# Filler matmuls that keep the tensor engine busy before the first scores, in the first attention steps and at the two GELU steps

A Trainium2 kernel in raw Bass, reviewed for correctness before it was run.

## The reference

~~~python
import numpy as np
import jax
import jax.numpy as jnp
def _softmax(x, axis=-1):
    return jax.nn.softmax(x, axis=axis)
def _gelu(x):
    return jax.nn.gelu(x, approximate=True)
def _silu(x):
    return jax.nn.silu(x)
def _sigmoid(x):
    return jax.nn.sigmoid(x)
def _layernorm(x, axis=-1, eps=1e-05):
    m = jnp.mean(x, axis=axis, keepdims=True)
    v = jnp.var(x, axis=axis, keepdims=True)
    return (x - m) / jnp.sqrt(v + eps)
def _scatter_add(tgt, idx, src, axis=0):
    return tgt.at[idx].add(src)
def _segment_sum(src, seg, n):
    return jax.ops.segment_sum(src, seg, n)
kernel_name = 'mk_recurrent_d1_jaxref_r8_1de646'
def setup_inputs(seed: int=0):
    np.random.seed(seed)
    _w = jnp.asarray
    def _L0_attn_setup():
        import jax, jax.numpy as jnp
        import numpy as np
        import math
        B, S, D, H = (4, 256, 128, 16)
        DK = D // H
        key = jax.random.key(seed)
        ks = jax.random.split(key, 5)
        scale = 1.0 / math.sqrt(D)
        return {'x': jax.random.normal(ks[0], (B, S, D), dtype=jnp.float32), 'Wv': jax.random.normal(ks[1], (D, D), dtype=jnp.float32) * scale, 'bv': jax.random.normal(ks[2], (D,), dtype=jnp.float32) * scale, 'Wo': jax.random.normal(ks[3], (D, D), dtype=jnp.float32) * scale, 'bo': jax.random.normal(ks[4], (D,), dtype=jnp.float32) * scale}
    _L0_attn_in = _L0_attn_setup()
    def _L0_ffn_setup():
        import jax, jax.numpy as jnp
        import numpy as np
        E = 8
        TOP_K = 2
        LN_EPS = 1e-05
        def _layernorm(x, g, b):
            mu = jnp.mean(x, axis=-1, keepdims=True)
            var = jnp.var(x, axis=-1, keepdims=True)
            return (x - mu) * jax.lax.rsqrt(var + LN_EPS) * g + b
        key = jax.random.key(seed)
        ks = jax.random.split(key, 4)
        B, T, H, HF = (4, 256, 128, 256)
        s_in = 1.0 / np.sqrt(H)
        s_hid = 1.0 / np.sqrt(HF)
        return {'x': jax.random.normal(ks[0], (B, T, H), dtype=jnp.float32), 'ln_g': jnp.ones((H,), dtype=jnp.float32), 'ln_b': jnp.zeros((H,), dtype=jnp.float32), 'rW': jax.random.normal(ks[1], (H, E), dtype=jnp.float32) * s_in, 'rb': jnp.zeros((E,), dtype=jnp.float32), 'W1': jax.random.normal(ks[2], (E, H, HF), dtype=jnp.float32) * s_in, 'b1': jnp.zeros((E, HF), dtype=jnp.float32), 'W2': jax.random.normal(ks[3], (E, HF, H), dtype=jnp.float32) * s_hid, 'b2': jnp.zeros((E, H), dtype=jnp.float32)}
    _L0_ffn_in = _L0_ffn_setup()
    _d = {'L0_attn_x': _L0_attn_in['x'], 'L0_attn_Wv': _L0_attn_in['Wv'], 'L0_attn_bv': _L0_attn_in['bv'], 'L0_attn_Wo': _L0_attn_in['Wo'], 'L0_attn_bo': _L0_attn_in['bo'], 'L0_ffn_ln_g': _L0_ffn_in['ln_g'], 'L0_ffn_ln_b': _L0_ffn_in['ln_b'], 'L0_ffn_rW': _L0_ffn_in['rW'], 'L0_ffn_rb': _L0_ffn_in['rb'], 'L0_ffn_W1': _L0_ffn_in['W1'], 'L0_ffn_b1': _L0_ffn_in['b1'], 'L0_ffn_W2': _L0_ffn_in['W2'], 'L0_ffn_b2': _L0_ffn_in['b2']}
    _x0 = _d['L0_attn_x']
    _d['L0_attn_x'] = jax.random.normal(jax.random.fold_in(jax.random.key(seed), 1), (4, 1024, 128), dtype=_x0.dtype)
    del _x0
    return _d
def reference(L0_attn_x, L0_attn_Wv, L0_attn_bv, L0_attn_Wo, L0_attn_bo, L0_ffn_ln_g, L0_ffn_ln_b, L0_ffn_rW, L0_ffn_rb, L0_ffn_W1, L0_ffn_b1, L0_ffn_W2, L0_ffn_b2):
    def _L0_attn_ref(x, Wv, bv, Wo, bo):
        import jax, jax.numpy as jnp
        import numpy as np
        import math
        B, S, D, H = (4, 256, 128, 16)
        DK = D // H
        b, s, d = x.shape
        h, dk = (H, DK)
        p = jnp.einsum('bsd,ed->bse', x, Wv) + bv
        p = p.reshape(b, s, h, dk).transpose(0, 2, 1, 3)
        q = k = v = p
        scores = jnp.einsum('bhqd,bhkd->bhqk', q, k) / math.sqrt(dk)
        attn = jax.nn.softmax(scores, axis=-1)
        out = jnp.einsum('bhqk,bhkd->bhqd', attn, v)
        out = out.reshape(b, s, h * dk)
        return jnp.einsum('bsd,ed->bse', out, Wo) + bo
    def _L0_ffn_ref(x, ln_g, ln_b, rW, rb, W1, b1, W2, b2):
        import jax, jax.numpy as jnp
        import numpy as np
        E = 8
        TOP_K = 2
        LN_EPS = 1e-05
        def _layernorm(x, g, b):
            mu = jnp.mean(x, axis=-1, keepdims=True)
            var = jnp.var(x, axis=-1, keepdims=True)
            return (x - mu) * jax.lax.rsqrt(var + LN_EPS) * g + b
        z = _layernorm(x, ln_g, ln_b)
        logits = jnp.einsum('bth,he->bte', z, rW) + rb
        probs = jax.nn.softmax(logits, axis=-1)
        topv, topi = jax.lax.top_k(probs, TOP_K)
        mask = jnp.sum(jax.nn.one_hot(topi, E, dtype=probs.dtype) * topv[..., None], axis=-2)
        denom = jnp.maximum(jnp.sum(mask, axis=-1, keepdims=True), 1e-08)
        w = mask / denom
        hid = jax.nn.gelu(jnp.einsum('bth,ehf->btef', z, W1) + b1, approximate=False)
        outs = jnp.einsum('btef,efh->bteh', hid, W2) + b2
        mixed = jnp.sum(outs * w[..., None], axis=2)
        return x + mixed
    x = L0_attn_x
    xn = _layernorm(x, axis=-1)
    s = _L0_attn_ref(xn, L0_attn_Wv, L0_attn_bv, L0_attn_Wo, L0_attn_bo)
    g = _silu(_L0_ffn_ref(xn, L0_ffn_ln_g, L0_ffn_ln_b, L0_ffn_rW, L0_ffn_rb, L0_ffn_W1, L0_ffn_b1, L0_ffn_W2, L0_ffn_b2))
    x = x + s * g
    return x
_drawn_inputs = setup_inputs
def setup_inputs(seed=0):
    import zlib
    import numpy as np
    out = dict(_drawn_inputs(seed))
    spreads = {'L0_ffn_ln_g': (1.0, 0.2),
     'L0_ffn_ln_b': (0.0, 0.1),
     'L0_ffn_rb': (0.0, 0.1),
     'L0_ffn_b1': (0.0, 0.292),
     'L0_ffn_b2': (0.0, 0.1)}
    factors = {}
    for name, (base, spread) in spreads.items():
        noise = np.random.default_rng([zlib.crc32(name.encode()), seed]).standard_normal(out[name].shape)
        drawn = base * np.exp(spread * noise) if base else spread * noise
        out[name] = jnp.asarray(drawn.astype(out[name].dtype))
    for name, factor in factors.items():
        out[name] = (out[name] * factor).astype(out[name].dtype)
    return out
~~~

## The kernel before

This version passed the check below.

Parts that the change does not touch are left out, as marked.

~~~python
from contextlib import ExitStack
import concourse.bass as bass
import numpy as np
from concourse import mybir
F32 = mybir.dt.float32
F32R = mybir.dt.float32r
BF16 = mybir.dt.bfloat16
I32 = mybir.dt.int32
U32 = mybir.dt.uint32
ALU = mybir.AluOpType
ACT = mybir.ActivationFunctionType
X = mybir.AxisListType.X
P = 128
B, S, D = 4, 1024, 128
H = 16
DK = D // H
N = B * S
NT = N // P
BLK = 512
NB = N // BLK
TB = BLK // P
E = 8
HF = 256
FC = HF // P
EPS = 1e-5
HG = H // 4
KT = S // P
QH = S // BLK
NU = B * HG
US = QH * KT
STEPS = NU * US
QR = D // DK
RH = S // QR
UT = 4 * RH // P
HR = RH // QH
assert HR == 32
PARTS = 2
EARLY_PARTS = 4
PROWS = 3 * DK
MPARTS = 2
KROWS = PROWS + MPARTS
VW = DK + 1
VPAD = H * VW + 32 - VW
SCALE = float(DK) ** -0.5
N2_LIMIT = 400.0
M2_LIMIT = float(np.float32(0.99 * N2_LIMIT / (D + 1) / 2))
M2_LIMIT_BITS = int(np.float32(M2_LIMIT).view(np.int32))
CREDIT = 2
ES = 4
PART_LOADS = 4 * 4
EXACT_LAST = PART_LOADS + 2 * 4
KQ_LOADS = 4 * 2
HI_ROW, LO_ROW, M_ROW = DK, 2 * DK, 4 * DK
HEAD_ROWS = M_ROW + MPARTS
SPARE_ROW = HEAD_ROWS
X_CHUNKS = ((0, 4), (4, 4), (8, 8), (16, 8), (24, 8))
NORMS = ((0, 8), (8, 8), (16, 16))
WARM = 4
EARLY = NB // B
TW = D + E
PT_RING = 4
VLAG = 2
HALVES = 2
HT = NT // HALVES
SLOTS = HT * 2 + E
QUADS = SLOTS // 4
HALF_ROWS = SLOTS * P
GELU_QUADS = 2
ROW_RING = 6
LOAD_TILES = 2
ROW_LOADS = ROW_RING // LOAD_TILES
W1W = HF + FC
W2W = FC * D + D
RANK_AT = ((6, 6, 7, 7, 8, 8), (17, 18, 19, 20, 22, 23))
COUNT_AT = (11, 24)
ASSIGN_AT = ((11, 12, 12, 13, 14), (25, 26, 27, 28, 30))
SCALE_Z_AT = ((9, 10, 10, 11), (18, 20, 22, 23))
EXP_AT = (14, 21)
WEIGH_AT = ((15, 15, 16), (31, 32, 33))
BIAS_AT = 22
COPY_HI_AT = 14
BIAS_COLS = 4
NORM_AT = 27
ZERO_AT = 8
SCALE_W1_AT = (27, 28, 29, 30)
SCATTER_AT = (15, 36)
MOE_AT = 41
MOE_STEP = 1.19
LOAD_LAG = 5
PLACE_AT = (59, 82)
BURST = 6
SILU_TILES = 4
SILUS = NT // SILU_TILES
CONSTS = 8
def timetable():
    uses = {}
    for n in range(NU - 1):
        uses[US * (n + 1) + 3] = [("turn", n)]
        uses[US * (n + 1) + 5] = [("project", n)]
    at = {}
    def place(what, earliest):
        g = int(earliest)
        while g in uses:
            g += 1
        uses[g] = [what]
        at[what] = g
        return g
    def both(kind, q, t):
        for i in range(4):
            t = max(t, place((kind, q, i), t) + 1 - MOE_STEP) + MOE_STEP
        return t
    def burst(first, t):
        g = int(t) + 2
        while g in uses:
            g += 1
        downs = [("down", first + i // 4, i % 4) for i in range(8)]
        uses[g] = downs[:BURST]
        at.update({what: g for what in uses[g]})
        t = g + 3
        for what in downs[BURST:]:
            t = max(t, place(what, t) + 1 - MOE_STEP) + MOE_STEP
        return g, t
    for h in range(HALVES):
        place(("count", h), COUNT_AT[h])
    for part in range(E * FC // BIAS_COLS):
        place(("bias", part), BIAS_AT + part)
    for g in range(EARLY, NB):
        place(("norm", g), NORM_AT + (g - EARLY) * 3 // 2)
    t = MOE_AT
    for k in range(QUADS):
        t = both("up", k, t)
    first, t = burst(0, t)
    gelu = [first]
    t = both("up", QUADS, t)
    t = both("up", QUADS + 1, t)
    for k in range(2, QUADS):
        t = both("down", k, t)
        t = both("up", QUADS + k, t)
    second, t = burst(QUADS, t)
    gelu.append(second)
    for k in range(2, QUADS):
        t = both("down", QUADS + k, t)
    uses[STEPS + 3] = [("turn", NU - 1)]
    uses[STEPS + 5] = [("project", NU - 1)]
    order = {}
    for g in sorted(uses):
        for what in uses[g]:
            order[what] = len(order)
    load = [at["down", (h + 1) * QUADS - 1, 3] + LOAD_LAG for h in range(HALVES)]
    return uses, at, order, gelu, load
USES, AT, ORDER, GELU_AT, LOAD_AT = timetable()
TURN_Z_AT = [AT["up", q, 0] - 1 for q in range(HALVES * QUADS)]
COMBINE_AT = [[g + 2 + i * 3 // 4 for i in range(HT)] for g in LOAD_AT]
SILU_AT = [COMBINE_AT[c * SILU_TILES // HT][c * SILU_TILES % HT + SILU_TILES - 1] + 2 for c in range(SILUS)]
GATE_AT = [g + 1 for g in SILU_AT]
Y_AT = {n: max(GATE_AT[n * UT // SILU_TILES] + 1 + n * UT % SILU_TILES, US * (n + 1) + 6) for n in range(NU)}
def build(nc, x, Wv, bv, Wo, bo, ln_g, ln_b, rW, rb, W1, b1, W2, b2, out):
    ctx = ExitStack()
    with ctx:
        def sb(name, shape, dt=F32):
            return ctx.enter_context(nc.sbuf_tensor(name, shape, dt))
        def sem(name):
            return ctx.enter_context(nc.semaphore(name))
        x_tok = sb("x_tok", [P, NT, D])
        xn_tok = sb("xn_tok", [P, NT, D])
        s_tok = sb("s_tok", [P, NT, D])
        pre = sb("pre", [P, QUADS, 4 * HF])
        v_tok = sb("v_tok", [P, NT, VPAD])
        exps = sb("exps", [P, ES, 4, BLK])
        k_ring = sb("k_ring", [P, 2, S], F32R)
        q_ring = sb("q_ring", [P, 2, S], F32R)
        w1_ring = sb("w1_ring", [P, 2, 4, W1W])
        w2_ring = sb("w2_ring", [P, 2, 4, W2W])
        z_ring = sb("z_ring", [P, 2, BLK])
# ... lines 175 to 181 left out
        act_dummy = sb("act_dummy", [1, 1])
        ident = sb("ident", [P, P])
        ones = sb("ones", [1, 1])
        head_sel = sb("head_sel", [P, H], BF16)
# ... lines 186 to 233 left out
        past = pre[:, 2, 0:SLOTS * E].rearrange("p (s e) -> p s e", e=E)
        def routing(quad, first, count):
            return pre[:, quad, first * HT * E:(first + count) * HT * E].rearrange("p (t e) -> p t e", e=E)
        lg = routing(4, 0, 1)
        ex = routing(4, 1, 1)
# ... lines 239 to 251 left out
        pair = [ctx.enter_context(nc.psum_tensor(f"pair{i}", [P, 2, BLK], F32)) for i in range(3)]
        bank_v = ctx.enter_context(nc.psum_tensor("bank_v", [P, BLK], F32))
        bank_f = ctx.enter_context(nc.psum_tensor("bank_f", [P, BLK], F32))
# ... lines 255 to 257 left out
        p_dram = nc.dram_tensor("p_dram", [H, HEAD_ROWS + 1, N], F32)
        w1_dram = nc.dram_tensor("w1_dram", [E, P, W1W], F32)
        w2_dram = nc.dram_tensor("w2_dram", [E, P, W2W], F32)
        z_dram = [nc.dram_tensor(f"z_dram{h}", [HALF_ROWS, D], F32) for h in range(HALVES)]
        place_dram = [nc.dram_tensor(f"place_dram{h}", [HALF_ROWS, 1], I32) for h in range(HALVES)]
        o_dram = nc.dram_tensor("o_dram", [2 * N + HALVES * HALF_ROWS, D], F32)
# ... lines 264 to 288 left out
        n2_mm = sem("n2_mm")
        n2_copied = sem("n2_copied")
        parts_ready = sem("parts_ready")
        parts_stored = [sem(f"parts_stored{i}") for i in range(2)]
# ... lines 293 to 357 left out
        def _(sp):
            def load_x(c):
                first, count = X_CHUNKS[c]
                sp.dma_start(x_tok[:, first:first + count, :], x_v[:, first:first + count, :]).then_inc(x_in[c], 16)
            load_x(0)
            sp.dma_start(wv_sb, Wv).then_inc(wv_in, 16)
# ... lines 364 to 366 left out
            R = E * FC
# ... lines 368 to 408 left out
            def load_unit(n):
                if n >= 2:
                    sp.wait_ge(pv_done, (n - 1) * US)
                if n == HG:
                    sp.wait_ge(hi_copied, 32)
                    for i in range(2):
                        sp.wait_ge(m_kept[1 + i], (NB - EARLY) // 2 * 16)
                load_keys(n)
                load_queries(n)
            for g in range(NB):
                tokens = slice(g * BLK, (g + 1) * BLK)
                sp.wait_ge(parts_ready, g + 1)
                hi_rows = (0, HI_ROW, LO_ROW + DK) if g < EARLY else (HI_ROW,)
                for row in hi_rows:
                    sp.dma_start(p_dram[:, row:row + DK, tokens], p_hi[:, g % 2, :]).then_inc(parts_stored[g % 2], 16)
                sp.dma_start(p_dram[:, LO_ROW:LO_ROW + DK, tokens], p_lo[:, g % 2, :]).then_inc(parts_stored[g % 2], 16)
                if g == EARLY:
                    for e in range(EARLY):
                        sp.wait_ge(n2_copied, e + 1)
                        sp.dma_start(p_dram[:, M_ROW, e * BLK:(e + 1) * BLK], m_blk[:, e, :]).then_inc(m_kept[0], 16)
                    for e in range(EARLY):
                        sp.wait_ge(parts_stored[e], stored(e))
                    sp.wait_ge(ring_cleared, 1)
                    load_keys(0)
                    sp.wait_ge(m_kept[0], 16 * EARLY)
                    sp.wait_ge(m_zeroed, 32)
                    load_queries(0)
# ... lines 436 to 520 left out
            for g in range(STEPS + 1):
# ... lines 522 to 524 left out
                if g == COPY_HI_AT:
                    for row in (0, LO_ROW + DK):
                        sp.dma_start(p_dram[:, row:row + DK, EARLY * BLK:], p_dram[:, HI_ROW:HI_ROW + DK, EARLY * BLK:]).then_inc(hi_copied, 16)
                if g == SCALE_W1_AT[-1] + 1:
                    sp.wait_ge(w1_scaled, 1)
                    sp.dma_start(w1_dram[:, :, 0:HF].rearrange("e p f -> p e f"), w1_stage).then_inc(w1_kept, 16)
                    sp.dma_start(w1_dram[:, :, HF:W1W].rearrange("e p c -> p e c"),
                                 b1p[:, :].rearrange("p (e c) -> p e c", c=FC)).then_inc(w1_kept, 16)
                for e in range(EARLY, NB):
                    if g == AT["norm", e] + 1:
                        store_norms(e)
# ... lines 536 to 561 left out
        def _(pool):
            pool.memset(ident[:, :], 0.0).then_inc(pool_chain, 1)
            pool.memset(head_sel[:, :], 0.5).then_inc(pool_chain, 1)
            pool.memset(before[:, :, :], 1.0).then_inc(pool_chain, 1)
            pool.memset(earlier[:, :], 1.0).then_inc(pool_chain, 1)
            pool.wait_ge(pool_chain, 4)
            pool.affine_select(out=ident[:, :], in_=ident[:, :], compare_op=ALU.not_equal, fill=1.0, base=0,
                               pattern=[[-1, P]], channel_multiplier=1).then_inc(consts_ready, 1)
            pool.affine_select(out=head_sel[:, :], in_=head_sel[:, :], compare_op=ALU.is_ge, fill=0.0, base=0,
# ... lines 571 to 583 left out
            pool.iota(slot_row, pattern=[[P, SLOTS]], base=0, channel_multiplier=0,
                      allow_small_or_imprecise_dtypes=True).then_inc(consts_ready, 1)
            pool.iota(slot_place[:, :, :], pattern=[[HALF_ROWS, HALVES], [1, SLOTS]], base=2 * N, channel_multiplier=SLOTS)
            pool.iota(token_place[:, :, :], pattern=[[2 * P, NT], [1, 2]], base=0, channel_multiplier=2).then_inc(places_ready, 1)
# ... lines 588 to 633 left out
        def _(act):
            act.wait_ge(consts_ready, 1)
            some = ident[:, 0:1]
            nc.scalar.activation(act_dummy[:, :], ident[0:1, 0:1], ACT.Sqrt).then_inc(act_dummy_ready, 1)
            nc.scalar.activation(k_ring[:, :, :], some.unsqueeze(2).broadcast_to([P, 2, S]), ACT.Copy, bias=1.0, scale=0.0
                                 ).then_inc(ring_cleared, 1)
# ... lines 640 to 643 left out
            act.wait_ge(wt_tr, 1)
            nc.scalar.copy(woT[:, :], bank_f[:, D:2 * D])
            nc.scalar.copy(cols[:, :], bank_f[:, 2 * D:2 * D + E * FC + 3]).then_inc(wt_copied, 1)
            act.wait_ge(wt_copied, 1)
            bv_col = cols[:, E * FC + 2:E * FC + 3]
# ... lines 649 to 685 left out
            act.wait_ge(act_dummy_ready, 1)
            nc.scalar.activation(act_dummy[:, :], ident[0:1, 0:1], ACT.Exp).then_inc(act_dummy_ready, 1)
            def gelu(h):
                act.wait_ge(bank_f_read, written("up", (h + 1) * QUADS - 1, 3))
# ... lines 690 to 698 left out
            for g in range(STEPS):
                for h in range(HALVES):
                    if g == EXP_AT[h]:
                        act.wait_ge(router_d, h + 1)
                        nc.scalar.activation(ex, lg, ACT.Exp).then_inc(router_ex, 1)
                    if g == GELU_AT[h]:
                        gelu(h)
                for c in range(SILUS):
# ... lines 707 to 718 left out
        def _(dve):
# ... lines 720 to 736 left out
            def statistics():
# ... lines 738 to 741 left out
                return nc.vector.bn_stats(stats[:, t, :], x_tok[:, t, :])
            def norm1(c, first, count, beside=None):
                some = slice(first, first + count)
                for t in range(first, first + count):
                    ins = nc.vector.bn_aggr(mv[:, t, :], stats[:, t, :])
                link(ins)
# ... lines 748 to 785 left out
            def keep_n2(g):
                dve.wait_ge(n2_mm, g + 1)
                nc.vector.tensor_scalar(m_blk[:, g, :].bitcast(F32R), bank_v[0:H, :], -1.0, None, ALU.mult).then_inc(n2_copied, 1)
            def router_weights():
                dve.wait_ge(wt_copied, 1)
# ... lines 791 to 793 left out
            def keep_router_bias():
                dve.wait_ge(biases_mm, 1)
                dve.wait_ge(bias_in, 32)
                link(nc.vector.tensor_tensor(rconst[:, :], bank_f[:, NT * E:NT * E + E], rb_bc[:, :], ALU.add))
            def keep_logits(h):
                mine = lg_all[:, h * HT:(h + 1) * HT, :]
# ... lines 800 to 803 left out
                dve.wait_ge(logits_kept, h + 1)
            def take(count):
                for _ in range(count):
                    ins = statistics()
                link(ins)
# ... lines 809 to 827 left out
            with dve.If(m2_bits > M2_LIMIT_BITS):
                with dve.Fori(0, NU // 2) as w:
                    for i in range(2):
                        for k in range(US):
                            qh, kt = divmod(k, KT)
                            for half in range(2):
                                step = ((w * 2 + i) * US + k) * 2 + half
                                dve.wait_ge(exact_mm, step + 2)
                                into = row_max[:, bass.ds((w // 2) * KT + kt, 1), bass.ds((w % 2) * 8 + (4 * i + 2 * half), 2), qh]
                                nc.vector.tensor_reduce(into.rearrange("p t h -> p (t h)"), pair[half][:, :, :], X,
                                                        ALU.max).then_inc(exact_max, 1)
                dve.wait_ge(exact_max, NU * US * 2 + CREDIT)
# ... lines 840 to 969 left out
                dve.wait_ge(gate_ready, n * UT // SILU_TILES + 1)
                some = slice(n * UT, (n + 1) * UT)
                link(nc.vector.tensor_tensor(s_tok[:, some, :], s_tok[:, some, :], xn_tok[:, some, :], ALU.mult))
                nc.vector.scalar_tensor_tensor(out=s_tok[:, some, :], in0=s_tok[:, some, :], scalar=0.5, in1=x_tok[:, some, :],
                                               op0=ALU.mult, op1=ALU.add).then_inc(y_ready, 1)
            def turn_out(m):
                qh = m % QH
                dve.wait_ge(pv_done, (m + 1) * KT)
                nc.vector.transpose(o_turned[:, qh, :, :], bank_v[:, :].rearrange("p (r s) -> p s r", s=QR)
                                    ).then_inc(o_turned_ready, 1)
                dve.wait_ge(o_turned_ready, m + 1)
                link(nc.vector.reciprocal(rden[:, qh, :], o_turned[:, qh, :, DK]))
                nc.vector.tensor_tensor(attn[:, qh, :, :], o_turned[:, qh, :, 0:DK],
                                        rden[:, qh, :].unsqueeze(2).broadcast_to([P, QR, DK]), ALU.mult).then_inc(attn_ready, 1)
            def read_bank(what, *arg):
                dve.wait_ge(bank_f_written, written(what, *arg))
                if what == "turn":
                    ins = nc.vector.tensor_copy(attnT[:, :].rearrange("p (j a r) -> p a j r", j=4, a=QH),
                                                bank_f[:, 0:4 * RH].rearrange("p (a j r) -> p a j r", j=4, a=QH))
                elif what == "project":
                    n = arg[0]
                    if n == 0:
                        dve.wait_ge(m_zeroed, 32)
                        for h in range(HALVES):
                            dve.wait_ge(z_zeroed[h], 16 * 2)
                    ins = nc.vector.tensor_tensor(s_tok[:, n * UT:(n + 1) * UT, :],
                                                  bank_f[:, 0:UT * D].rearrange("p (t d) -> p t d", t=UT),
                                                  bo_bc[:, :].unsqueeze(1).broadcast_to([P, UT, D]), ALU.add)
                elif what == "bias":
                    some = slice(arg[0] * BIAS_COLS, (arg[0] + 1) * BIAS_COLS)
                    ins = nc.vector.tensor_tensor(b1p[:, some], bank_f[:, 0:BIAS_COLS], cols[:, some], ALU.add)
                elif what == "norm":
                    g = arg[0]
                    if g < EARLY + 2:
                        dve.wait_ge(m_kept[0], 16 * EARLY)
                    else:
                        dve.wait_ge(m_kept[1 + g % 2], (g - EARLY) // 2 * 16)
                    ins = nc.vector.tensor_scalar(m_blk[:, g % 2, :].bitcast(F32R), bank_f[0:H, :], -1.0, None, ALU.mult)
                elif what == "count":
                    ins = nc.vector.tensor_copy(counts, bank_f[:, 0:2 * HT * E].rearrange(
                        "p (a t e) -> p a t e", a=2, e=E))
                elif what == "up":
                    q, i = arg
                    h, k = divmod(q, QUADS)
                    if k == Z0_QUAD and i == 0 and h == 0:
                        for c in range(HALVES):
                            dve.wait_ge(scattered[c], HT * 2 * 16)
                    if i == 0:
                        dve.wait_ge(w1_in[q % 2], (q // 2 + 1) * 16 * 4)
                    ins = nc.vector.tensor_tensor(pre[:, k, i * HF:(i + 1) * HF].rearrange("p (c t) -> p c t", c=FC),
                                                  bank_f[:, 0:HF].rearrange("p (c t) -> p c t", c=FC),
                                                  w1_ring[:, q % 2, i, HF:W1W].unsqueeze(2).broadcast_to([P, FC, P]), ALU.add)
                elif what == "down":
                    q, i = arg
                    if i == 0:
                        dve.wait_ge(w2_in[q % 2], (q // 2 + 1) * 16 * 4)
                        if q >= 2:
                            dve.wait_ge(o_stored[q % 2], q // 2 * 64)
                    ins = nc.vector.tensor_tensor(o_ring[:, q % 2, i, :], bank_f[:, 0:D], w2_ring[:, q % 2, i, FC * D:W2W], ALU.add)
                ins.then_inc(bank_f_read, 1)
                dve.wait_ge(bank_f_read, written(what, *arg))
            def beside(g):
                for q in range(HALVES * QUADS):
                    if g == TURN_Z_AT[q]:
                        turn_z(q)
                for h in range(HALVES):
                    for part in range(6):
                        if g == RANK_AT[h][part]:
                            rank_experts(h, part)
                    for part in range(5):
                        if g == ASSIGN_AT[h][part]:
                            assign(h, part)
                    for part in range(HT // TB):
                        if g == SCALE_Z_AT[h][part]:
                            scale_z(h, part)
                    for part in range(3):
                        if g == WEIGH_AT[h][part]:
                            weigh(h, part)
                    for i in range(HT):
                        if g == COMBINE_AT[h][i]:
                            combine(h, i)
                for part in range(4):
                    if g == SCALE_W1_AT[part]:
                        scale_w1(part)
                for c in range(SILUS):
                    if g == GATE_AT[c]:
                        gate(c)
                for n in range(NU - 1):
                    if g == Y_AT[n]:
                        finish_y(n)
            norm2()
            keep_router_bias()
            for h in range(HALVES):
                keep_logits(h)
            dve.wait_ge(consts_ready, 9)
            for g in range(STEPS + VLAG):
                if g >= VLAG and (g - VLAG) % KT == KT - 1:
                    turn_out((g - VLAG) // KT)
                for use in USES.get(g, []):
                    read_bank(*use)
                beside(g)
            for g in (STEPS + 3, STEPS + 5):
                for use in USES[g]:
                    read_bank(*use)
            for c in range(SILUS):
                if GATE_AT[c] >= STEPS + VLAG:
                    gate(c)
            for n in range(NU):
                if n == NU - 1 or Y_AT[n] >= STEPS + VLAG:
                    finish_y(n)
        @block.tensor
        def _(pe):
            pe.sem_inc(exact_mm, 1)
            pe.sem_inc(exact_max, CREDIT)
            pe.wait_ge(consts_ready, 1)
            def keep_warm(count):
                for _ in range(count):
                    nc.tensor.matmul(bank_v[:, 0:P], ident[:, :], ident[:, :], start=True, stop=True)
            keep_warm(WARM)
            pe.wait_ge(wv_in, 32)
            nc.tensor.transpose(pair[0][:, 0, 0:D], wv_sb, ident[:, :]).then_inc(wv_tr, 1)
            pe.wait_ge(wv_copied, 1)
            nc.tensor.matmul(bank_g[0][:, 0:D], wvT, wvT, start=True, stop=False)
            nc.tensor.matmul(bank_g[0][:, 0:D], bv_bc[0:1, :], bv_bc[0:1, :], start=False, stop=True).then_inc(gram_mm, 1)
            pe.wait_ge(rows_in, 16 * 5)
            nc.tensor.transpose(bank_f[:, D:2 * D], wo_sb, ident[:, :])
            R = E * FC + 3
            nc.tensor.transpose(bank_f[:, 2 * D:2 * D + R], rows, ident[0:R, 0:R]).then_inc(wt_tr, 1)
            pe.wait_ge(row_sum_ready, 1)
            nc.tensor.transpose(bank_g[1][0:1, 0:P], row_sum[:, :], ident[:, :]).then_inc(row_sum_tr, 1)
            def project_bias():
                nc.tensor.matmul(bank_f[:, NT * E:NT * E + E], b_wide, rw_sb[:, :], start=True, stop=True).then_inc(biases_mm, 1)
            def turn_x(g):
                pe.wait_ge(xn_ready, g + 1)
                if g >= 2:
                    pe.wait_ge(xT_copied, g - 1)
                for t in range(TB):
                    ins = nc.tensor.transpose(pair[0][:, g % 2, t * P:(t + 1) * P], xn_tok[:, g * TB + t, :], ident[:, :])
                ins.then_inc(xT_tr, 1)
            def project_p(g):
                pe.wait_ge(xT_copied, g + 1)
                if g >= 2:
                    pe.wait_ge(pT_copied, g - 1)
                nc.tensor.matmul(pair[1][:, g % 2, :], wvT, xnT[:, g % 2, :], start=True, stop=True).then_inc(pT_mm, 1)
            def rows_p(g):
                if g == 0:
                    pe.wait_ge(router_in, 1)
                else:
                    pe.wait_ge(p_copied, g)
                for t in range(TB):
                    ins = nc.tensor.matmul(p_rows[:, t, 0:TW], xnT[:, g % 2, t * P:(t + 1) * P], wv_rw[:, :], start=True, stop=True)
                ins.then_inc(p_mm, 1)
            def norms_p(g):
                pe.wait_ge(sq_ready, g + 1)
                if g >= 1:
                    pe.wait_ge(n2_copied, g)
                nc.tensor.matmul(bank_v[0:H, :], head_sel[:, :], sqT[:, g, :], start=True, stop=True).then_inc(n2_mm, 1)
            def prologue():
                for s in range(NB):
                    turn_x(s)
                    if s >= 1:
                        project_p(s - 1)
                        rows_p(s - 1)
                    if s == 3:
                        project_bias()
                    if 2 <= s < 2 + EARLY:
                        norms_p(s - 2)
                project_p(NB - 1)
            def first_scores(h):
                if h == 0:
                    pe.wait_ge(xT_copied, NB)
                elif h == 1:
                    pe.wait_ge(pT_copied, NB)
                else:
                    pe.wait_ge(p_copied, NB)
                scores(h // 2, h % 2)
            def scores(g, half):
                n, k = divmod(g, US)
                qh, kt = divmod(k, KT)
                h = 2 * g + half
                if k == 0 and half == 0:
                    pe.wait_ge(kq_in[n % 2], 16 * (n // 2 + 1) * KQ_LOADS)
                if h >= 3:
                    pe.wait_ge(exp_done, h - 2)
                for j in range(2 * half, 2 * half + 2):
                    ins = nc.tensor.matmul(pair[h % 3][:, j % 2, :], k_ring[32 * j:32 * j + KROWS, n % 2, kt * P:(kt + 1) * P],
                                           q_ring[32 * j:32 * j + KROWS, n % 2, qh * BLK:(qh + 1) * BLK], start=True, stop=True)
                ins.then_inc(scores_done, 1)
            pe.wait_ge(m2_ready, 1)
            m2_bits = pe.value_load(m2[0:1, 0:1].bitcast(I32))
            with pe.If(m2_bits > M2_LIMIT_BITS):
                prologue()
                rows_p(NB - 1)
                pe.wait_ge(p_copied, NB)
                with pe.Fori(0, NU // 2) as w:
                    for i in range(2):
                        pe.wait_ge(exact_in, (w * 2 + i + 1) * 16 * PART_LOADS)
                        for k in range(US):
                            qh, kt = divmod(k, KT)
                            for half in range(2):
                                step = ((w * 2 + i) * US + k) * 2 + half
                                pe.wait_ge(exact_max, step - 1 + CREDIT)
                                for j in range(2 * half, 2 * half + 2):
                                    ins = nc.tensor.matmul(pair[half][:, j % 2, :],
                                                           k_ring[32 * j:32 * j + PROWS, 0, kt * P:(kt + 1) * P],
                                                           q_ring[32 * j:32 * j + PROWS, 0, qh * BLK:(qh + 1) * BLK],
                                                           start=True, stop=True)
                                ins.then_inc(exact_mm, 1)
                pe.wait_ge(exact_max2, 1)
                for g in range(NB):
                    if g >= 2:
                        pe.wait_ge(exact_neg, g - 1)
                    for t in range(TB):
                        ins = nc.tensor.transpose(bank_m[g % 2][0:H, t * P:(t + 1) * P], row_max2[:, g * TB + t, :], ident[:, :])
                    ins.then_inc(exact_tr, 1)
                pe.wait_ge(exact_split, 1)
                pe.wait_ge(exact_in, NU * 16 * PART_LOADS + 16 * EXACT_LAST)
                for h in range(3):
                    first_scores(h)
            with pe.Else():
                prologue()
                rows_p(NB - 1)
                for h in range(3):
                    first_scores(h)
            def values(g):
                n, k = divmod(g, US)
                qh, kt = divmod(k, KT)
                pe.wait_ge(exp_done, 2 * g + 2)
                if g == 0:
                    pe.wait_ge(n2_copied, EARLY)
                    pe.wait_ge(consts_ready, CONSTS)
                if kt == 0 and n * QH + qh >= 1:
                    pe.wait_ge(o_turned_ready, n * QH + qh)
                for j in range(4):
                    first = VW * ((n % HG) * 4 + j)
                    ins = nc.tensor.matmul(bank_v[32 * j:32 * j + 32, :], v_tok[:, (n // HG) * KT + kt, first:first + 32],
                                           exps[:, g % ES, j, :], start=(kt == 0), stop=(kt == KT - 1))
                ins.then_inc(pv_done, 1)
            def write_bank(what, *arg):
                before_it = ORDER[(what, *arg)]
                if before_it:
                    pe.wait_ge(bank_f_read, before_it)
                else:
                    pe.wait_ge(logits_kept, HALVES)
                if what == "turn":
                    pe.wait_ge(attn_ready, (arg[0] + 1) * QH)
                    for a in range(QH):
                        ins = nc.tensor.transpose(bank_f[:, a * P:(a + 1) * P], attn[:, a, :, :].rearrange("p q d -> p (q d)"),
                                                  ident[:, :])
                elif what == "project":
                    for t in range(UT):
                        ins = nc.tensor.matmul(bank_f[:, t * D:(t + 1) * D], attnT[:, t * P:(t + 1) * P], woT[:, :],
                                               start=True, stop=True)
                elif what == "bias":
                    if arg[0] == 0:
                        pe.wait_ge(w1_staged, 16)
                    for at in range(BIAS_COLS):
                        e, c = divmod(arg[0] * BIAS_COLS + at, FC)
                        ins = nc.tensor.matmul(bank_f[:, at:at + 1], w1_stage[:, e, c * P:(c + 1) * P],
                                               cols[:, E * FC + 1:E * FC + 2], start=True, stop=True)
                elif what == "norm":
                    pe.wait_ge(sq_ready, arg[0] + 1)
                    ins = nc.tensor.matmul(bank_f[0:H, :], head_sel[:, :], sqT[:, arg[0], :], start=True, stop=True)
                elif what == "count":
                    pe.wait_ge(chosen_ready, arg[0] + 1)
                    picked = chosen.rearrange("p t e -> p (t e)")
                    nc.tensor.matmul(bank_f[:, 0:HT * E], earlier[:, :], picked, start=True, stop=True)
                    ins = nc.tensor.matmul(bank_f[:, HT * E:2 * HT * E], every[:, :], picked, start=True, stop=True)
                elif what == "up":
                    q, i = arg
                    if i == 0:
                        pe.wait_ge(z_turned, q + 1)
                        pe.wait_ge(w1_in[q % 2], (q // 2 + 1) * 16 * 4)
                    for c in range(FC):
                        ins = nc.tensor.matmul(bank_f[:, c * P:(c + 1) * P], w1_ring[:, q % 2, i, c * P:(c + 1) * P],
                                               zT[:, q % 2, i * P:(i + 1) * P], start=True, stop=True)
                elif what == "down":
                    q, i = arg
                    h, k = divmod(q, QUADS)
                    if i == 0:
                        pe.wait_ge(w2_in[q % 2], (q // 2 + 1) * 16 * 4)
                        pe.wait_ge(gelu_done, h * QUADS // GELU_QUADS + k // GELU_QUADS + 1)
                    for c in range(FC):
                        ins = nc.tensor.matmul(bank_f[:, 0:D], pre[:, k, (i * FC + c) * P:(i * FC + c + 1) * P],
                                               w2_ring[:, q % 2, i, c * D:(c + 1) * D], start=(c == 0), stop=(c == FC - 1))
                ins.then_inc(bank_f_written, 1)
            pe.wait_ge(small_in, 16)
            for g in range(STEPS + VLAG):
                if g < STEPS:
                    for half in range(2):
                        if 2 * g + half >= 3:
                            scores(g, half)
                if g >= VLAG:
                    values(g - VLAG)
                for use in USES.get(g, []):
                    write_bank(*use)
            for g in (STEPS + 3, STEPS + 5):
                for use in USES[g]:
                    write_bank(*use)
_INS = ['L0_attn_x', 'L0_attn_Wv', 'L0_attn_bv', 'L0_attn_Wo', 'L0_attn_bo', 'L0_ffn_ln_g', 'L0_ffn_ln_b', 'L0_ffn_rW',
        'L0_ffn_rb', 'L0_ffn_W1', 'L0_ffn_b1', 'L0_ffn_W2', 'L0_ffn_b2']
def kernel(**inputs):
    import numpy as _np
    import concourse.bacc as _bacc
    from concourse.bass_utils import run_bass_kernel_spmd as _run
    nc = _bacc.Bacc("TRN2", target_bir_lowering=False, num_devices=1)
    arrays, args = {}, []
    for name in _INS:
        a = _np.ascontiguousarray(inputs[name])
        arrays[f"in_{name}"] = a
        args.append(nc.dram_tensor(f"in_{name}", a.shape, mybir.dt.from_np(a.dtype), kind="ExternalInput").ap())
    result = nc.dram_tensor("out_x", (B, S, D), F32, kind="ExternalOutput").ap()
    build(nc, *args, result)
    r = _run(nc, [arrays], core_ids=[0])
    return r.results[0]["out_x"]
~~~

## The change

The tensor engine's clock falls back when the array sits idle, so the change fills known idle stretches with throwaway products of the identity matrix. `keep_warm` now takes its target. Twelve products go to the head of `bank_v` between the prologue and the first scores. Four go to the last 128 columns of `bank_f` in each of steps 0 to 3, and twenty-four more follow each GELU burst. No result reads these values, so the output should be unchanged and only the timing should improve.

~~~diff
--- before.py
+++ after.py
@@ -55,8 +55,12 @@
 SPARE_ROW = HEAD_ROWS
 X_CHUNKS = ((0, 4), (4, 4), (8, 8), (16, 8), (24, 8))
 NORMS = ((0, 8), (8, 8), (16, 16))
 WARM = 4
+WARM_GAP = 12
+WARM_STEP = 4
+WARM_GELU = 24
+WARM_AT = range(0, 4)
 EARLY = NB // B
 TW = D + E
 PT_RING = 4
 VLAG = 2
@@ -1081,12 +1085,13 @@
         def _(pe):
             pe.sem_inc(exact_mm, 1)
             pe.sem_inc(exact_max, CREDIT)
             pe.wait_ge(consts_ready, 1)
-            def keep_warm(count):
+            def keep_warm(count, into):
                 for _ in range(count):
-                    nc.tensor.matmul(bank_v[:, 0:P], ident[:, :], ident[:, :], start=True, stop=True)
-            keep_warm(WARM)
+                    nc.tensor.matmul(into, ident[:, :], ident[:, :], start=True, stop=True)
+            spare_v, spare_f = bank_v[:, 0:P], bank_f[:, 3 * P:4 * P]
+            keep_warm(WARM, spare_v)
             pe.wait_ge(wv_in, 32)
             nc.tensor.transpose(pair[0][:, 0, 0:D], wv_sb, ident[:, :]).then_inc(wv_tr, 1)
             pe.wait_ge(wv_copied, 1)
             nc.tensor.matmul(bank_g[0][:, 0:D], wvT, wvT, start=True, stop=False)
@@ -1188,8 +1193,10 @@
                     first_scores(h)
             with pe.Else():
                 prologue()
                 rows_p(NB - 1)
+                pe.wait_ge(n2_copied, EARLY)
+                keep_warm(WARM_GAP, spare_v)
                 for h in range(3):
                     first_scores(h)
             def values(g):
                 n, k = divmod(g, US)
@@ -1262,8 +1269,12 @@
                 if g >= VLAG:
                     values(g - VLAG)
                 for use in USES.get(g, []):
                     write_bank(*use)
+                if g in WARM_AT:
+                    keep_warm(WARM_STEP, spare_f)
+                if g in GELU_AT:
+                    keep_warm(WARM_GELU, spare_f)
             for g in (STEPS + 3, STEPS + 5):
                 for use in USES[g]:
                     write_bank(*use)
 _INS = ['L0_attn_x', 'L0_attn_Wv', 'L0_attn_bv', 'L0_attn_Wo', 'L0_attn_bo', 'L0_ffn_ln_g', 'L0_ffn_ln_b', 'L0_ffn_rW',
~~~

## The check

The check is the build for the chip, then a run in the instruction-level simulator with its race detector on. The run must end, and the outputs must be finite and agree with the reference within bounds. The ways it can end:

A. it passes
B. a data race: two accesses to the same memory (SBUF, PSUM or DRAM) that nothing orders, a PSUM bank conflict among them
C. a semaphore race: a wait that different increments can meet, or an increment or clear that is not ordered with a wait and can change what the wait sees
D. deadlock or hang: instructions wait on each other for ever, whether the build finds the cycle, the simulator stops, or the run times out
E. NaN or inf turns up in an output or on the way
F. wrong values: finite, but they differ from the reference by more than the check allows
G. a read of memory that was never written or still holds another tile's data, or an access out of bounds
H. the build refuses the kernel: no space, an operand or instruction that the hardware rules do not allow, or a check of the builder such as low-precision accumulation
I. the chip stops the program with an error

## The review, before the run

**1. `bank_f`, filler after a GELU burst (least trusted).**
- At each step in `GELU_AT` the timetable places six `("down", …)` uses. Each goes through `write_bank`, which waits for the previous read (`pe.wait_ge(bank_f_read, before_it)`) and ends in `ins.then_inc(bank_f_written, 1)`.
- After the sixth use, PE goes straight to `keep_warm(WARM_GELU, spare_f)` with no wait. That same increment releases DVE to run `tensor_tensor(o_ring[:, q % 2, i, :], bank_f[:, 0:D], …)`.
- PE therefore writes columns 384:512 on 128 partitions while DVE reads columns 0:128 on the same partitions. The bytes are disjoint, but 512 fp32 columns are one 2 KiB bank.
- The Trainium skill's PSUM page counts a TensorE write against a VectorE read in one bank and quadrant as a collision, disjoint columns included.
- The overlap is not marginal. Twenty-four 128-column matmuls take at least 1.3 µs warm, and the DVE read takes about (120+128)/0.96 ≈ 260 ns, starting on the same semaphore.
- The next wait on `bank_f_read` sits in the next `write_bank`, after the filler.

**2. `bank_f`, steps 0 to 3.**
- The first scheduled use is `count` at step 11, and only it waits for `logits_kept`. The filler at steps 0–3 has no such wait.
- DVE runs `keep_router_bias`, which reads `bank_f[:, NT*E:NT*E+E]` (256:264), after `norm2()`.
- By step 0 PE has waited on `p_copied`, `kq_in`, `n2_copied` and `small_in`. No shown line makes any of these follow that read. This is a second unordered pair in the same bank.

**3. Byte overlap in `bank_f`.**
- Columns read by DVE: `turn`, `project`, `count` and `up` 0:256, `down` 0:128, `bias` 0:4, router bias 256:264.
- Only `norm` reads all 512 columns. Its uses sit at steps 27–34, and later `write_bank` calls wait for those reads before any GELU filler. A checker that compares only addresses would find nothing.
- The existing code hands the bank over whole, even for 4- or 128-column uses, and does not ping-pong its halves. That fits a bank-level rule.

**4. `bank_v`, twelve products in `pe.Else`.**
- `pe.wait_ge(n2_copied, EARLY)` with EARLY = 8/4 = 2 puts them after both `keep_n2` reads. `values(0)` comes later in PE order and opens with `start=(kt == 0)`. Safe.

**5. Deadlock.**
- SP already waits for `n2_copied` 1 and 2 before it stores the norms and loads the queries for the first scores. The new wait adds no cycle. The fillers carry no semaphore operations, so all counts stand.

**6. Accumulation bits.**
- `start=True` on `spare_f` clears bits only in `bank_f`. Each `down` pair (c=0, c=1) is finished before the filler, and the next group starts with its own `start`. The running sum in `bank_v` is in another bank and is untouched. Safe.

**7. Later reads of `bank_f`.**
- PE completes matmuls in order, so the next `bank_f_written` follows the filler. Only the read of the preceding use is exposed.

**8. Operands and numerics.**
- `ident` is [128,128] fp32, guarded by `consts_ready`. Both targets are 128 columns within one bank. Nothing reads the filler values, and they are finite. The shapes match the existing `keep_warm`, which already builds.

The open question is whether the detector works per bank or per byte. With bank granularity, item 1 cannot escape.

A 0.20, B 0.74, C 0.01, D 0.01, E 0.01, F 0.01, G 0.005, H 0.005, I 0.01

Forecast: B.

## The result

The version failed with a data race.

~~~text
PsumBankConflict: PSUM bank conflict (core 0): DVE READ(bank_f) and the earlier PE WRITE(bank_f) both use PSUM bank 7, partitions 0-31, and nothing orders them: the earlier instruction is PE instruction #137 and engine DVE is only synchronized with PE instructions through #85. Two engines may not access one 2048-byte PSUM bank within the same 32-partition quadrant at the same time, reads included and whether or not their bytes overlap (here partitions 0-127 on PE and 0-127 on DVE): the bank is one single-ported RAM per partition and the hardware does not arbitrate. On trn2 the NEFF runs to completion and NRT reports TRAINIUM_NC_ERROR_TYPE_PSUM_COLLISION (NRT_EXEC_COMPLETED_WITH_ERR, code 1004), a colliding read can return corrupted data and a colliding Activation or DVE write is mostly dropped; measured for every pairing of a PE write, an Activation read or write and a DVE read or write in one block, clean across quadrants and across banks. Order the two with a semaphore wait, or put them on different banks. (neuron-cc's scheduler fences such pairs, in a pass concourse does not run; Tile serializes the accesses to each PSUM bank.)
Prior Instruction I-8408 :  PE Matmult out=[dt.float32@bank_f_set+384:[[512, 128], [1, 128]]] in=[dt.float32@ident_set:[[128, 128], [1, 128]], dt.float32@ident_set:[[128, 128], [1, 128]]] start_tensor_calc=True stop_tensor_calc=True tile_size=(128, 128) tile_position=(0, 0) 
Current Instruction I-6194 : DVE TensorTensor wait:S[bias_in]>=32 out=[dt.float32@rconst_set:[[8, 128], [1, 8]]] in=[dt.float32@bank_f_set+256:[[512, 128], [1, 8]], dt.float32@rb_bc_set:[[8, 128], [1, 8]]] op=AluOpType.add  update:S[dve_chain]++1
~~~

## The repair

A later version passed the same check. Against the failing version:

~~~diff
--- before.py
+++ after.py
@@ -51,21 +51,21 @@
 EXACT_LAST = PART_LOADS + 2 * 4
 KQ_LOADS = 4 * 2
 HI_ROW, LO_ROW, M_ROW = DK, 2 * DK, 4 * DK
 HEAD_ROWS = M_ROW + MPARTS
 SPARE_ROW = HEAD_ROWS
 X_CHUNKS = ((0, 4), (4, 4), (8, 8), (16, 8), (24, 8))
 NORMS = ((0, 8), (8, 8), (16, 16))
 WARM = 4
 WARM_GAP = 12
-WARM_STEP = 4
+WARM_STEP = 2
 WARM_GELU = 24
-WARM_AT = range(0, 4)
+WARM_AT = range(1, 5)
 EARLY = NB // B
 TW = D + E
 PT_RING = 4
 VLAG = 2
 HALVES = 2
 HT = NT // HALVES
 SLOTS = HT * 2 + E
 QUADS = SLOTS // 4
 HALF_ROWS = SLOTS * P
@@ -1083,19 +1083,19 @@
                     finish_y(n)
         @block.tensor
         def _(pe):
             pe.sem_inc(exact_mm, 1)
             pe.sem_inc(exact_max, CREDIT)
             pe.wait_ge(consts_ready, 1)
             def keep_warm(count, into):
                 for _ in range(count):
                     nc.tensor.matmul(into, ident[:, :], ident[:, :], start=True, stop=True)
-            spare_v, spare_f = bank_v[:, 0:P], bank_f[:, 3 * P:4 * P]
+            spare_v = bank_v[:, 0:P]
             keep_warm(WARM, spare_v)
             pe.wait_ge(wv_in, 32)
             nc.tensor.transpose(pair[0][:, 0, 0:D], wv_sb, ident[:, :]).then_inc(wv_tr, 1)
             pe.wait_ge(wv_copied, 1)
             nc.tensor.matmul(bank_g[0][:, 0:D], wvT, wvT, start=True, stop=False)
             nc.tensor.matmul(bank_g[0][:, 0:D], bv_bc[0:1, :], bv_bc[0:1, :], start=False, stop=True).then_inc(gram_mm, 1)
             pe.wait_ge(rows_in, 16 * 5)
             nc.tensor.transpose(bank_f[:, D:2 * D], wo_sb, ident[:, :])
             R = E * FC + 3
@@ -1150,18 +1150,22 @@
                 scores(h // 2, h % 2)
             def scores(g, half):
                 n, k = divmod(g, US)
                 qh, kt = divmod(k, KT)
                 h = 2 * g + half
                 if k == 0 and half == 0:
                     pe.wait_ge(kq_in[n % 2], 16 * (n // 2 + 1) * KQ_LOADS)
                 if h >= 3:
                     pe.wait_ge(exp_done, h - 2)
+                if g in WARM_AT:
+                    keep_warm(WARM_STEP, pair[h % 3][:, 0, 0:P])
+                if g - 1 in GELU_AT and half == 0:
+                    keep_warm(WARM_GELU, pair[h % 3][:, 0, 0:P])
                 for j in range(2 * half, 2 * half + 2):
                     ins = nc.tensor.matmul(pair[h % 3][:, j % 2, :], k_ring[32 * j:32 * j + KROWS, n % 2, kt * P:(kt + 1) * P],
                                            q_ring[32 * j:32 * j + KROWS, n % 2, qh * BLK:(qh + 1) * BLK], start=True, stop=True)
                 ins.then_inc(scores_done, 1)
             pe.wait_ge(m2_ready, 1)
             m2_bits = pe.value_load(m2[0:1, 0:1].bitcast(I32))
             with pe.If(m2_bits > M2_LIMIT_BITS):
                 prologue()
                 rows_p(NB - 1)
@@ -1264,22 +1268,18 @@
             for g in range(STEPS + VLAG):
                 if g < STEPS:
                     for half in range(2):
                         if 2 * g + half >= 3:
                             scores(g, half)
                 if g >= VLAG:
                     values(g - VLAG)
                 for use in USES.get(g, []):
                     write_bank(*use)
-                if g in WARM_AT:
-                    keep_warm(WARM_STEP, spare_f)
-                if g in GELU_AT:
-                    keep_warm(WARM_GELU, spare_f)
             for g in (STEPS + 3, STEPS + 5):
                 for use in USES[g]:
                     write_bank(*use)
 _INS = ['L0_attn_x', 'L0_attn_Wv', 'L0_attn_bv', 'L0_attn_Wo', 'L0_attn_bo', 'L0_ffn_ln_g', 'L0_ffn_ln_b', 'L0_ffn_rW',
         'L0_ffn_rb', 'L0_ffn_W1', 'L0_ffn_b1', 'L0_ffn_W2', 'L0_ffn_b2']
 def kernel(**inputs):
     import numpy as _np
     import concourse.bacc as _bacc
     from concourse.bass_utils import run_bass_kernel_spmd as _run
~~~

## Which parts matter

Each of these was run through the same check:

- only the part of the repair at lines 60 to 62 (from `WARM_STEP = 4`) of the failing version: failed with a data race, as before
- only the part of the repair at lines 1159 to 1159 (from `for j in range(2 * half, 2 * half + 2):`) of the failing version: failed with a data race, as before
- only the part of the repair at lines 1273 to 1276 (from `if g in WARM_AT:`) of the failing version: passed the check

## Why

**The fault.** The filler in the first attention steps writes `bank_f` while DVE may still need that bank for a prologue result. The lines are `spare_v, spare_f = bank_v[:, 0:P], bank_f[:, 3 * P:4 * P]` and, in PE's main loop, `if g in WARM_AT: keep_warm(WARM_STEP, spare_f)`.

The message names a PE matmul of `ident` into `bank_f` at +384, which is `spare_f`. The other party is a DVE add from `bank_f` +256, eight columns, into `rconst`, which is `keep_router_bias`. NT*E = 32*8 = 256, so the offset fits. Columns 384:512 and 256:264 do not overlap, but one row of `bank_f` is 512 fp32 values, a single 2 KiB bank, and both accesses span partitions 0-127.

**Why nothing orders them.** The scheduled traffic on `bank_f` goes through `write_bank`. Its first use is `count` at step 11, and that use waits for `logits_kept`. DVE calls `keep_logits` after `keep_router_bias`. The line that raises `logits_kept` is left out, but `keep_logits` ends with `dve.wait_ge(logits_kept, h + 1)`; if it is raised there, that wait protects the bias read.

The filler at steps 0 to 3 comes before step 11 and has no such wait. PE has by then waited for `p_copied`, `kq_in`, `n2_copied`, `small_in` and, from `scores(1, 1)` on, `exp_done`. No printed line makes any of them follow the bias read. In the other direction the filler carries no increment, and no printed DVE wait before the bias read depends on a PE instruction after the filler. The tool says DVE is synchronized with PE only through #85, and the filler is #137.

The filler in the message cannot be one of the GELU fillers. PE reaches those only after many waits on `bank_f_read`, which DVE increments in `read_bank`, after `keep_router_bias`. Counting the printed matmuls and transposes on the `pe.Else` path from one puts #85 at the last product of `rows_p(NB - 1)` and #137 at the last filler of step 3; that the tool counts this way is an inference from the fit.

**What the repair does.** Deleting the two `keep_warm(…, spare_f)` blocks from the main loop is the part that passes alone. It removes the `bank_f` filler, so it ends the conflict and does not just hide it, but it also gives up those fillers.

The added lines in `scores` bring them back, into `pair[h % 3][:, 0, 0:P]`. For h >= 3 they stand after `pe.wait_ge(exp_done, h - 2)`, the wait that already frees that pair for the next scores. For h < 3 they inherit the waits of `first_scores`. The score matmul with `start=True` then overwrites the columns on the same engine. The full repair passed with them. Added alone, with the `bank_f` filler kept, they failed.

The constants, `WARM_STEP = 2` and `range(1, 5)`, do not cure it. Alone, with `bank_f` still the target, they failed with a data race. Dropping the name `spare_f` is tidying. The twelve products into `bank_v` stay as they were.

**Not settled.** The GELU filler breaks the same rule by the code: PE writes columns 384:512 straight after the sixth `down`, and that use's `bank_f_written` releases a DVE read of columns 0:128. The check stopped earlier, and no run isolates this pair. For the two parts that failed, no message is printed, so which pair tripped them is not shown.

## On a chip

It could do harm on a chip if the two accesses overlap in time. By the Trainium skill's page "PSUM — Partial Sum Buffer", a TensorE write against a VectorE read in one bank and quadrant raises `PSUM_COLLISION` (status 1004), and the read can return wrong data even at disjoint columns, which here would corrupt `rconst`. No run shown tells whether they overlap in real timing.

## The review in hindsight

The letter was right, and item 2 names the exact pair that the tool reported: the filler at steps 0–3 against `keep_router_bias`. The deciding step was listing what PE had waited for by step 0 and noting that "No shown line makes any of these follow that read", after seeing that only `count` at step 11 waits for `logits_kept`.

The order of the items differed from the order in which the check meets them. The review put the GELU filler first as "least trusted". A check that stops at the first conflict meets the step filler sooner: every GELU filler lies behind waits on `bank_f_read`, and DVE raises that only after `keep_router_bias`. The reasoning of item 1 holds by the printed code, but no run isolates the GELU pair.

The 0.20 on A came from "whether the detector works per bank or per byte". The stated check counts a PSUM bank conflict as a data race, and the PSUM page it cited defines a collision by bank and quadrant, so that doubt could have been smaller.

Item 4, the twelve products in `bank_v`, is borne out: they stayed unchanged in the version that passed.

## What to carry to other kernels

When throwaway work is added to a PSUM bank, judge it by bank and 32-partition quadrant, not by columns: spare columns in a bank that another engine reads are not free. List every access to the bank by another engine from the prologue on, reads and writes, and check that each is ordered with the added write by a wait; a wait inside the normal write routine does not cover writes that are issued before it. The repair that passed put the filler in a bank that the same engine had just been granted by an existing wait and was about to overwrite; elsewhere, check that the wait covers every access by other engines to that bank and quadrant, and that no accumulation group is open there.
